# A change to a kernel

A Trainium2 kernel in raw Bass. Each change is traced through the code before it is run; then its result is given, and at the end why.

## The inputs

From the reference program:

~~~python
kernel_name = 'mk_adaln_d2_jaxref_r8_429ca6'
~~~

The reference program's inputs, by name, type and shape:

~~~text
L0_attn_x: float32 [32, 256, 128]
L0_attn_w_q: float32 [128, 128]
L0_attn_w_k: float32 [128, 128]
L0_attn_w_v: float32 [128, 128]
L0_attn_g_q: float32 [8]
L0_attn_g_k: float32 [8]
L0_attn_w_o: float32 [128, 128]
L0_attn_b_o: float32 [128]
L0_attn_gamma: float32 [128]
L0_attn_beta: float32 [128]
L0_ffn_controller: float32 [128, 32, 4]
L0_ffn_f1: float32 [128, 32, 4, 32]
L0_ffn_bias: float32 [32, 4, 32]
L0_ffn_f2: float32 [32, 4, 32, 128]
L0_c: float32 [32, 128]
L0_wmod: float32 [128, 768]
L1_attn_Wq: float32 [128, 128]
L1_attn_bq: float32 [128]
L1_attn_Wk: float32 [128, 128]
L1_attn_bk: float32 [128]
L1_attn_Wv: float32 [128, 128]
L1_attn_bv: float32 [128]
L1_attn_Wo: float32 [128, 128]
L1_attn_bo: float32 [128]
L1_ffn_w1_w: float32 [512, 128]
L1_ffn_w1_s: float32 [512]
L1_ffn_w2_w: float32 [512, 128]
L1_ffn_w2_s: float32 [512]
L1_ffn_h1_w: float32 [512, 512]
L1_ffn_h1_s: float32 [512]
L1_ffn_h2_w: float32 [512, 512]
L1_ffn_h2_s: float32 [512]
L1_ffn_w3_w: float32 [128, 512]
L1_ffn_w3_s: float32 [128]
L1_c: float32 [32, 128]
L1_wmod: float32 [128, 768]
~~~

## The kernel

This version passes the check below. Parts that the changes do not touch are left out, as marked.

~~~python
from contextlib import ExitStack
import numpy as np
import concourse.bass as bass
from concourse import mybir
F32 = mybir.dt.float32
F32R = mybir.dt.float32r
F16 = mybir.dt.float16
BF16 = mybir.dt.bfloat16
I32 = mybir.dt.int32
ALU = mybir.AluOpType
ACT = mybir.ActivationFunctionType
AX = mybir.AxisListType
# ... lines 13 to 17 left out
H = 16
HD = D // H
# ... lines 20 to 228 left out
def attention_0(nc, ctx, dram, sbuf, psum):
# ... lines 230 to 256 left out
    stack = [sb(f"stack{i}", [P, 2, TT * H, 4, HD], F16) for i in range(2)]
# ... lines 258 to 275 left out
    hi_done, lo_done, key_stacked, query_stacked, qT_done, kT_done = map(
        sem, ("hi", "lo", "key_stacked", "query_stacked", "qT", "kT"))
# ... lines 278 to 369 left out
    def part(p, i):
        return stack[p][:, :, :, i, :].rearrange("p k h d -> p (k h) d")
    def normed():
        return qkn[:, :, :, :].rearrange("p k t (h d) -> p (k t h) d", d=HD)
    def run():
        with nc.Block() as block:
# ... lines 376 to 394 left out
            def _(pe):
# ... lines 396 to 420 left out
                def turn_keys(n, p):
                    pe.wait_ge(key_stacked, n + 1)
                    pe.wait_ge(values_done, n + 1)
                    pe.wait_ge(logits_done, up_to(n + 2))
                    for t in range(TT):
                        for g in range(G):
                            last = nc.tensor.transpose(PT16[:, g * T + t * P:g * T + (t + 1) * P],
                                                       stack[p][:, 1, t * H + G * g:t * H + G * (g + 1), :, :].rearrange("p h s d -> p (h s d)"),
                                                       ident16[:, :])
                    last.then_inc(kstack_psum, 1)
                def turn_queries(n, p):
                    pe.wait_ge(kT_done, n + 1)
                    pe.wait_ge(query_stacked, n + 1)
                    for t in range(TT):
                        for g in range(G):
                            last = nc.tensor.transpose(PT16[:, g * T + t * P:g * T + (t + 1) * P],
                                                       stack[p][:, 0, t * H + G * g:t * H + G * (g + 1), :, :].rearrange("p h s d -> p (h s d)"),
# ... lines 438 to 477 left out
                def step(b, p):
                    if isinstance(b, int) and b == -2:
                        pe.wait_ge(wg_done, 2)
                    for pair in range(CHUNKS // 2):
                        if there(b):
                            scores(b, p, 2 * pair)
                            scores(b, p, 2 * pair + 1)
                        if pair == 0:
                            if there(b - 1):
                                heads(b - 1, 1 - p, G - 1)
                            if isinstance(b, int) and b == B:
                                bound_sums(pe)
                            if there(b + 2):
                                project_qk(b + 2)
                            if there(b + 2) or there(b + 1):
                                project_logits_v(b, p)
                        elif there(b):
                            heads(b, p, pair - 1)
                        if pair == 1 and there(b + 1):
                            turn_keys(b + 1, 1 - p)
                        if pair == 2:
                            if there(b + 1):
                                turn_queries(b + 1, 1 - p)
                            if there(b):
                                turn_gates(b, p)
                        if pair == 3:
                            if there(b - 1):
                                project_out(b - 1, 1 - p)
                            if there(b + 3):
                                turn(b + 3)
                every(pe, step)
            @block.scalar
            def _(act):
                def square(n):
                    act.wait_ge(qk_psum, n + 1)
                    wait(act, norm2_done, n)
                    nc.scalar.activation(squares[:, :, :].rearrange("p a d -> p (a d)"), PQ, ACT.Square).then_inc(squares_done, 1)
                def gate(n, p):
                    act.wait_ge(gate_in_done, n + 1)
                    wait(act, gates_done, n)
                    nc.scalar.activation(gate_tanh[:, :, :, :].rearrange("p k t v -> p t k v"),
                                         gate_in[:, :].rearrange("p (t k v) -> p t k v", t=TT, k=2),
                                         ACT.Tanh, scale=0.5 / SPLIT_SCALE).then_inc(gate_tanh_done, 1)
                    wait(act, gates_psum, n - 1)
                    wait(act, values_done, n)
                    act.wait_ge(gate_tanh_done, n + 1)
                    nc.scalar.activation(gate_k[:, :], gate_tanh[:, 1, :, :].rearrange("p t v -> p (t v)"), ACT.Identity,
                                         bias=gate_k_bias, scale=0.375)
                    nc.scalar.activation(gate_q[p][:, :, :].rearrange("p t (v d) -> p (t v) d", d=HD),
                                         gate_tanh[:, 0, :, :].rearrange("p t v -> p (t v)").unsqueeze(2).broadcast_to([P, TT * H, HD]),
                                         ACT.Identity, bias=gate_q_bias, scale=0.1875).then_inc(gates_done, 1)
                def gT_out(n):
                    act.wait_ge(gates_psum, n + 1)
                    wait(act, oT_done, n)
                    nc.scalar.copy(gT[:, :], PG).then_inc(gT_done, 1)
                def prob(b, c):
                    act.wait_ge(scores_ready, b * CHUNKS + (c + 1))
                    wait(act, heads_done, b * G + (c // 2 - 1))
                    nc.scalar.activation(probs[:, c % 4, :, :, 0:T].rearrange("p r k q -> p (r k) q"),
                                         SC[c % 2].rearrange("p (a q) -> p a q", q=T), ACT.Tanh,
                                         bias=tanh_bias, scale=SHARPNESS / SPLIT_SCALE ** 2).then_inc(probs_ready, 1)
                def step(b, p):
                    for c in range(CHUNKS):
                        if there(b):
                            prob(b, c)
                        if c == 0 and there(b + 1):
                            gate(b + 1, 1 - p)
                        if c == 1 and there(b + 2):
                            square(b + 2)
                        if c == 5 and there(b):
                            gT_out(b)
                every(act, step)
            @block.gpsimd
            def _(pool):
                def gate_out(n, p):
                    pool.wait_ge(mod_gate_loaded[p], n * 8 + (16 - 8 * p))
                    wait(pool, projected, n - 1)
                    nc.gpsimd.tensor_tensor(wo_gated[p][:, :], wo[:, :], mod_gate[p][:, 0, :], ALU.mult).then_inc(wo_done, 1)
                    pool.wait_ge(xhat_done, n + 1)
                    nc.gpsimd.tensor_tensor(tiles(n), tiles(n), mod_gate[p][:, 1:2, :].broadcast_to([P, TT, D]),
# ... lines 558 to 566 stand in the diff
                    if fresh:
                        norm_1(pool, b + 3)
                        modulate(pool, b + 3, 1 - p)
                    if there(b):
                        gate_out(b, p)
# ... lines 572 to 578 stand in the diff
            @block.vector
            def _(dve):
                def turned_out(n, p):
                    dve.wait_ge(turned, n + 1)
                    wait(dve, vl_psum, n)
                    nc.vector.tensor_copy(hT[p][:, :], PT[:, 0:T]).then_inc(hT_done, 1)
                    nc.vector.tensor_scalar(xnT[:, :], PT[:, T:2 * T], gammacol[:, :], betacol[:, :], ALU.mult, ALU.add).then_inc(xnT_done, 1)
                def square_sums(n):
                    dve.wait_ge(squares_done, n + 1)
                    wait(dve, newton, n * RSQRT_STEPS)
                    nc.vector.tensor_reduce(norm2[:, :], squares[:, :, :], AX.X, ALU.add).then_inc(norm2_done, 1)
                def newton_step(n, k):
                    if k == 1:
                        dve.wait_ge(norm2_done, n + 1)
                        ins = nc.vector.tensor_scalar(norm2c[:, :], norm2[:, :], NORM_FLOOR, (RSQRT_LEAD * SPLIT_SCALE) ** -2, ALU.max, ALU.mult)
                    else:
                        dve.wait_ge(newton, n * RSQRT_STEPS + (k - 1))
                    if k == 2:
                        ins = nc.vector.tensor_scalar(seed[:, :].bitcast(I32), norm2c[:, :].bitcast(I32), -0.5, RSQRT_MAGIC,
                                                      ALU.mult, ALU.add)
                    if k == 3:
                        ins = nc.vector.tensor_tensor(nw[0][:, :], seed[:, :], seed[:, :], ALU.mult)
                    if k == 4:
                        ins = nc.vector.tensor_tensor(nw[1][:, :], nw[0][:, :], norm2c[:, :], ALU.mult)
                    if k == 5:
                        ins = nc.vector.scalar_tensor_tensor(out=nw[2][:, :], in0=nw[1][:, :], scalar=-10.0 / 3.0, in1=nw[1][:, :],
                                                             op0=ALU.add, op1=ALU.mult)
                    if k == 6:
                        ins = nc.vector.scalar_tensor_tensor(out=nw[3][:, :], in0=nw[2][:, :], scalar=5.0, in1=seed[:, :],
                                                             op0=ALU.add, op1=ALU.mult)
                    if k == 7:
                        ins = nc.vector.tensor_tensor(nw[4][:, :], nw[3][:, :], nw[3][:, :], ALU.mult)
                    if k == 8:
                        ins = nc.vector.scalar_tensor_tensor(out=nw[5][:, :], in0=nw[4][:, :], scalar=-0.5 * RSQRT_LEAD ** 2, in1=norm2c[:, :],
                                                             op0=ALU.mult, op1=ALU.mult)
                    if k == 9:
                        wait(dve, gate_in_done, n)
                        ins = nc.vector.scalar_tensor_tensor(out=rnorm[:, :], in0=nw[5][:, :], scalar=1.5, in1=nw[3][:, :],
                                                             op0=ALU.add, op1=ALU.mult)
                    ins.then_inc(newton, 1)
                def scale(n):
                    dve.wait_ge(newton, n * RSQRT_STEPS + RSQRT_STEPS)
                    wait(dve, lo_done, n)
                    nc.vector.tensor_tensor(qkn[:, :, :, :].rearrange("p k t (h d) -> p t k h d", d=HD),
                                            PQ.rearrange("p (t k h d) -> p t k h d", t=TT, k=2, d=HD),
                                            rnorm[:, :].rearrange("p (t k h) -> p t k h", t=TT, k=2).unsqueeze(4).broadcast_to([P, TT, 2, H, HD]),
                                            ALU.mult).then_inc(qkn_done, 1)
                def split_high(n, p):
                    dve.wait_ge(qkn_done, n + 1)
                    wait(dve, kstack_psum, n - 1)
                    wait(dve, qstack_psum, n - 1)
                    nc.vector.tensor_copy(part(p, 0), normed()).then_inc(hi_done, 1)
                def split_low(n, p):
                    dve.wait_ge(hi_done, n + 1)
                    nc.vector.tensor_tensor(part(p, 1), normed(), part(p, 0), ALU.subtract).then_inc(lo_done, 1)
                def logits_out(n):
                    dve.wait_ge(vl_psum, n + 1)
                    wait(dve, gate_in_done, n)
                    nc.vector.tensor_copy(logits[:, :], PL).then_inc(logits_done, 1)
                def gate_sums(n):
                    dve.wait_ge(newton, n * RSQRT_STEPS + RSQRT_STEPS)
                    dve.wait_ge(logits_done, n + 1)
                    wait(dve, gate_tanh_done, n)
                    def by_value(ap):
                        return ap.rearrange("p (a r g) -> p a r g", a=2 * TT, r=G)
                    nc.vector.tensor_tensor(by_value(gate_in[:, :]), by_value(logits[:, :]),
                                            rnorm[:, :].rearrange("p (a g r) -> p a r g", a=2 * TT, r=G), ALU.mult).then_inc(gate_in_done, 1)
                def values(n, p):
                    dve.wait_ge(vl_psum, n + 2)
                    dve.wait_ge(gates_done, n + 1)
                    wait(dve, heads_done, n * G - G)
                    nc.vector.tensor_tensor(vdiag[p], PV.rearrange("p (a r d) -> p a r d", r=G, d=HD),
                                            gate_k[:, :].rearrange("p (a r) -> p a r", r=G).unsqueeze(3).broadcast_to([P, TT * G, G, HD]),
                                            ALU.mult).then_inc(values_done, 1)
                def keys_out(n, p):
                    dve.wait_ge(kstack_psum, n + 1)
                    wait(dve, scores_ready, n * CHUNKS - CHUNKS)
                    nc.vector.tensor_copy(kT[p][:, :, :].rearrange("p g k -> p (g k)"), PT16).then_inc(kT_done, 1)
                def queries_out(n, p):
                    dve.wait_ge(qstack_psum, n + 1)
                    wait(dve, scores_ready, n * CHUNKS - CHUNKS)
                    nc.vector.tensor_copy(qT[p][:, :, :].rearrange("p g k -> p (g k)"), PT16).then_inc(qT_done, 1)
                def heads_out(n):
                    dve.wait_ge(heads_done, n * G + G)
                    dve.wait_ge(gT_done, n + 1)
                    wait(dve, projected, n)
                    nc.vector.scalar_tensor_tensor(out=oT[:, :], in0=PO[:, 0:T], scalar=PO[:, T:UNIT], in1=gT[:, :],
                                                   op0=ALU.add, op1=ALU.mult).then_inc(oT_done, 1)
                def residual(n):
                    dve.wait_ge(projected, n + 1)
                    dve.wait_ge(x_biased, n + 1)
                    nc.vector.tensor_tensor(tiles(n), tiles(n), PP.rearrange("p (t d) -> p t d", t=TT), ALU.add).then_inc(x_done, 1)
                def step(b, p):
                    older, old, new, next_, turns = there(b - 2), there(b - 1), there(b + 1), there(b + 2), there(b + 3)
                    ahead = turns and not (isinstance(b, int) and b == -3)
                    def newton_of(*ks):
                        if next_:
                            for k in ks:
                                newton_step(b + 2, k)
                    if ahead:
                        stats_1(dve, b + 3)
                    if older:
                        residual(b - 2)
                    if ahead:
                        norm_1a(dve, b + 3)
                    if old:
                        heads_out(b - 1)
                    if new:
                        values(b + 1, 1 - p)
                    if next_:
                        logits_out(b + 2)
                    if ahead:
                        norm_1b(dve, b + 3)
                    if next_:
                        square_sums(b + 2)
                    newton_of(1)
                    if new:
                        keys_out(b + 1, 1 - p)
                    newton_of(2)
                    if ahead:
                        stats_2(dve, b + 3, 0)
                    newton_of(3)
                    if ahead:
                        stats_2(dve, b + 3, 1)
                    newton_of(4)
                    if ahead:
                        norm_2a(dve, b + 3)
                    newton_of(5, 6)
                    if new:
                        queries_out(b + 1, 1 - p)
                    newton_of(7, 8, 9)
                    if ahead:
                        norm_2b(dve, b + 3)
                    if next_:
                        scale(b + 2)
                        gate_sums(b + 2)
                    if turns:
                        turned_out(b + 3, 1 - p)
                    if next_:
                        split_high(b + 2, p)
                        split_low(b + 2, p)
                    if isinstance(b, int) and b == B - 1:
                        bound_squares(dve)
                nc.vector.tensor_tensor(by_gate[:, :, :], wqk[:, :].rearrange("p (k d) -> p k d", k=2), gqk[:, :, :], ALU.mult).then_inc(wg_done, 1)
                dve.wait_ge(wg_done, 1)
                for k in range(2):
                    last = nc.vector.tensor_reduce(wg[:, k, :].rearrange("p (r g) -> p r g", r=G),
                                                   by_gate[:, k, :].rearrange("p (g r d) -> p r g d", g=G, r=G), AX.X, ALU.add)
                last.then_inc(wg_done, 1)
                every(dve, step)
                bound_reduces(dve)
        assert sorted(numbers) == list(range(min(numbers), max(numbers) + 1))
        with nc.Block() as block:
            @block.gpsimd
            def _(pool):
                pool.sem_clear(range(min(numbers), max(numbers) + 1))
    return run, {"load": load, "norm_1": norm_1, "modulate": modulate, "norm_2": norm_2, "stats_1": stats_1, "norm_1a": norm_1a,
                 "norm_1b": norm_1b, "stats_2": stats_2, "norm_2a": norm_2a, "norm_2b": norm_2b}
GT = 32
NE, NS_, NF = 32, 4, 32
SLOTS = NE * NS_
CB_ = 8
NCHUNK = B // CB_
CG = CB_ * T // GT
TG = P // GT
EB = 512 // CG
ROUNDS = NE // EB
HB = 4
def experts_0(nc, ctx, dram, sbuf, psum, following):
    def sem(name):
        return dram["semaphores"].enter_context(nc.semaphore("e_" + name))
    def sb(name, shape, dt=F32):
        return ctx.enter_context(nc.sbuf_tensor("e_" + name, shape, dt))
    X, ident, minus_half, eps = (sbuf[k] for k in ("X", "ident", "minus_half", "eps"))
    ctrl, f1, f2, bias, tie, first_row, piece0 = sbuf["experts"]
    mod_norm = [sb(f"mod_norm{i}", [P, 2, D]) for i in range(HB)]
    gates = sb("gates", [P, CB_, D])
    stats, moments = sb("stats", [P, TT, 6]), sb("moments", [P, TT, 2])
    vareps, rstd = sb("vareps", [P, TT]), sb("rstd", [P, TT])
    centred = sb("centred", [P, TT, D])
    h = [sb(f"h{i}", [P, TT, D]) for i in range(HB)]
    hT_taken = [sb(f"hT_taken{i}", [P, 2 * T]) for i in range(2)]
    best = sb("best", [P, T // GT])
    takenT = sb("takenT", [P, 2 * CB_, T])
    slots = [sb(f"slots{i}", [P, SLOTS * CG]) for i in range(2)]
    inner = [sb(f"inner{i}", [P, EB, CG]) for i in range(2)]
    relued = [sb(f"relued{i}", [P, EB, CG]) for i in range(ROUNDS)]
    givenT = [sb(f"givenT{i}", [P, TG, D]) for i in range(4)]
    delta = [sb(f"delta{i}", [P, TT, D]) for i in range(2)]
    unread = sb("unread", [P, 1])
    pieces = dram["check_pieces"]
    piece = [piece0, sb("piece1", [P, CHECK])]
    piece_r, lost_sums = sb("piece_r", [P, CHECK], F32R), sb("lost_sums", [P, len(pieces)])
    worst, total = sb("worst", [P, 1]), sb("total", [1, 1])
    piece_loaded = [sem(f"piece_loaded{i}") for i in range(2)]
    piece_rounded, piece_compared, piece_summed = map(sem, ("piece_rounded", "piece_compared", "piece_summed"))
    worst_done, worst_turned, total_done = map(sem, ("worst", "worst_turned", "total"))
    tie_parts, part_rows = sb("tie_parts", [P, GT], BF16), sb("part_rows", [P, P], BF16)
    sent = [s[:, :].rearrange("p (s g) -> p s g", g=CG) for s in slots]
    given = [s[:, :].rearrange("p (g s) -> p g s", s=SLOTS) for s in slots]
    bank = [psum[:, 512 * i:512 * (i + 1)] for i in range(8)]
    B_HT, B_TAKEN = bank[0][:, 0:T], bank[0][:, T:2 * T]
    B_SCORE, B_OUT = bank[1][:, 0:T], bank[1][:, T:2 * T]
    B_TURN, B_SLOTS = bank[2:4], bank[4:8]
    w_loaded, mod_loaded, gates_loaded, ties_ready = dram["experts_loaded"], sem("mod_loaded"), sem("gates_loaded"), sem("ties")
    half_psum = sem("half_psum")
    stats_done, moments_done, vareps_done, rstd_done, centred_done, h_done = map(
        sem, ("stats", "moments", "vareps", "rstd", "centred", "h"))
    turned, turned_done, logits_psum, best_done, takenT_done = map(
        sem, ("turned", "turned_done", "logits_psum", "best", "takenT"))
    sent_psum, sent_done, inner_psum, inner_done, relued_done = map(
        sem, ("sent_psum", "sent", "inner_psum", "inner", "relued"))
    given_psum, given_dve, given_act = map(sem, ("given_psum", "given_dve", "given_act"))
    turned_back, givenT_dve, givenT_act, out_psum, delta_done, x_done = map(
        sem, ("turned_back", "givenT_dve", "givenT_act", "out_psum", "delta", "x_done"))
    TB_ = CB_ * TT
    LAG = CB_ + 1
    STEPS = B + LAG + 1
    QUARTERS = range(4, 8)
    PIECE_LAG = 5
    def front(n):
        return 0 <= n < B
    def back(i):
        u = i - LAG
# ... lines 803 to 2066 left out
def ffn_1_opening(nc, ctx, dram, sbuf, psum):
# ... lines 2068 to 2080 left out
    full_done, hi_done, lo_done, psum_done = map(sem, ("full0", "hi0", "lo0", "psum0"))
# ... lines 2082 to 2132 left out
    def low(pool, n):
# ... lines 2134 to 2136 left out
        nc.gpsimd.tensor_tensor(lo[:, 0, :], full[:, 0, :], hi[:, 0, :].bitcast(F32), ALU.subtract).then_inc(lo_done, 1)
# ... lines 2138 to 2153 left out
def ffn_1(nc, ctx, dram, sbuf, psum, split, opening):
# ... lines 2155 to 2173 left out
    hi_done, lo_done = [sem(f"hi{i}") for i in range(4)], [sem(f"lo{i}") for i in range(4)]
# ... lines 2175 to 2188 left out
    def make_low(eng, subtract, layer, n, k):
# ... lines 2190 to 2192 left out
        done = lo_dve if low_on_dve(layer, k) else lo_done
# ... lines 2194 to 2213 left out
    def tensor(pe):
        def value_ready(layer, n, k):
            if split:
                pe.wait_ge(hi_done[layer], n * blocks[layer] + (k + 1))
                pe.wait_ge((lo_dve if low_on_dve(layer, k) else lo_done)[layer], low_count(layer, n, k))
# ... lines 2219 to 2531 left out
def kernel(**inputs):
# ... lines 2533 to 2540 left out
    rope = np.stack([np.concatenate([cos, cos], 1), np.concatenate([-sin, sin], 1)]) * f32(SPLIT_SCALE)
# ... lines 2542 to 2583 left out
~~~

## The check

Each version is built for the chip and then run in the instruction-level simulator with its race detector on. The run must end, and the outputs must be finite and agree with the reference within bounds. A version can fail by a data race, a semaphore race, a deadlock, NaN or inf, wrong values, a read of memory that it has not written, or a refusal by the build. The simulator fills memory that was never written with NaN and refuses most reads of bytes that still belong to an earlier tile.

## Change 1, to the kernel above

~~~diff
--- before.py
+++ after.py
@@ -558,9 +558,8 @@
                                             ALU.add).then_inc(x_biased, 1)
                 def pair_up(dst, src):
                     return nc.gpsimd.tensor_tensor(dst, src, ones16[:, 0:1].unsqueeze(2).unsqueeze(3).broadcast_to([P, TT * H, 2, HD]), ALU.mult)
-                def double(n, p):
+                def double_queries(n, p):
                     pool.wait_ge(lo_done, n + 1)
-                    pair_up(stack[p][:, 1, :, 2:4, :], stack[p][:, 1, :, 0:2, :]).then_inc(key_stacked, 1)
                     pair_up(stack[p][:, 0, :, 3:1:-1, :], stack[p][:, 0, :, 0:2, :]).then_inc(query_stacked, 1)
                 def step(b, p):
                     fresh = there(b + 3) and not (isinstance(b, int) and b == -3)
@@ -572,7 +571,7 @@
                     if fresh:
                         norm_2(pool, b + 3)
                     if there(b + 2):
-                        double(b + 2, p)
+                        double_queries(b + 2, p)
                 nc.gpsimd.memset(ones16[:, :], 1.0).then_inc(ones_set, 1)
                 pool.wait_ge(ones_set, 1)
                 every(pool, step)
~~~

### Trace

1. The diff, in order.
 - Hunk 1: `double` becomes `double_queries`. The line `pair_up(stack[p][:, 1, :, 2:4, :], stack[p][:, 1, :, 0:2, :]).then_inc(key_stacked, 1)` is removed. The wait on `lo_done` and the query line with `query_stacked` stay. Buffer touched: `stack[p]`, key half (index 1), parts 2 and 3. Semaphore touched: `key_stacked`.
 - Hunk 2: the call `double(b + 2, p)` becomes `double_queries(b + 2, p)`. No index changes.

2. Name check. `double_queries` is defined before `step` in the same function and takes `(n, p)`. The call passes two arguments. No printed line still calls `double`. The names resolve.

3. Who increments `key_stacked`? It is created in the map `("hi", "lo", "key_stacked", "query_stacked", "qT", "kT")`. The only printed increment was the removed `.then_inc(key_stacked, 1)`. The vector block is printed whole: `split_high` increments `hi_done`, `split_low` increments `lo_done`, and none of its other functions names `key_stacked`. The scalar block is printed whole: `squares_done`, `gate_tanh_done`, `gates_done`, `gT_done`, `probs_ready`. The pool block, with the diff, gives `wo_done`, `x_biased`, `query_stacked`, `ones_set`. None raises `key_stacked`.

4. Who waits on it? `turn_keys` begins with `pe.wait_ge(key_stacked, n + 1)`. It is unchanged by the diff. At n = 0 it needs 1; at n = 1 it needs 2; at the last n = B - 1 it needs B. With no increment the value stays 0, so the first trip is already unmet.

5. Is `turn_keys` reached? In the tensor `step`, `if pair == 1 and there(b + 1): turn_keys(b + 1, 1 - p)`. With b = -1 this is `turn_keys(0, ...)`. `every(pe, step)` walks from negative b, as `b == -2` is tested, so the call for n = 0 is met on b = -1. The PE queue stops there.

6. Could a left-out line supply the increment? Lines 258 to 369 include the shared helpers `norm_1`, `modulate`, `norm_2`, `stats_1`, which concern the norm of x and were not altered. Lines 376 to 394 open the block, presumably with the DMA queue; the tensor part is lines 396 to 477. An increment there in the passing version would have made the count disagree with `n + 1`: the pool line alone gave exactly one per n, matching the waits 1, 2, ..., B. A second source would let the wait pass early. The printed counts therefore point to a single source.

7. What follows from the stall? With PE held at `key_stacked` ≥ 1, the later lines of `turn_keys(0)` do not issue, so `last.then_inc(kstack_psum, 1)` never comes. The vector queue then reaches `keys_out(0, ...)`, at `dve.wait_ge(kstack_psum, n + 1)`, needing 1, and stops. `kT_done` stays 0, so `turn_queries` could not pass either. ScalarE reaches `prob(0, 0)` with `scores_ready` ≥ 1, which needs PE's scores, and stops. Pool runs on until its own `lo_done` or `projected` waits lack increments.

8. Would anything fail before the stall? The key half's parts 2 and 3 are now unwritten by any printed line: `split_high` writes `part(p, 0)` and `split_low` writes `part(p, 1)`. The transpose in `turn_keys` reads `stack[p][:, 1, t * H + G * g:t * H + G * (g + 1), :, :]`, all four parts, of which parts 2 and 3 would be NaN from unwritten memory. That read stands behind the wait of step 4, so it is not reached. A race with the query pair-up: it touches index 0 only, still behind `lo_done`, and its transposes wait on `query_stacked`; that place is sound.

9. Does the query side lose an order it had through the key line? `pair_up` for queries reads parts 0 and 1 of index 0, written by DVE and covered by `lo_done` ≥ n + 1. It writes parts 3 and 2 through `3:1:-1`, previously read by the transposes of n - 2; `lo_done` follows `split_high`, which waits `qstack_psum` ≥ n - 1. The order holds without the removed line.

10. Weighing. The fault met first, on every schedule, is the wait on `key_stacked` with no printed increment at n = 0; the unwritten key parts lie behind it. The forecast is a hang on the tensor queue, with the vector and scalar queues following. The one reservation is an increment in a left-out line, which the matching counts of step 6 make unlikely.

Verdict before the run: it deadlocks (chance of passing: 2 in 100).

### Result

The version deadlocked.

~~~text
DeadlockException: Deadlock detected!
simulate(): machine quiescent with 9 timeline(s) still parked — deadlock:
  The program has branches, so an instruction said to be still to come may never run.
  Core 0: PE is stuck at I-379 (EventSemaphore, just before kernel.py:427): a0_key_stacked (Sem161) is 0 and must be >= 1. Nothing found on this core adds to it under that name.
  Core 0: ACT is stuck at I-1709 (Activation, kernel.py:536): a0_scores_ready (Sem168) is 0 and must be >= 1. PE I-410 (Matmult, kernel.py:456) would add 1, but comes 27 instructions after I-379, where PE is stuck; 79 more instructions would add to it.
  Core 0: PL is stuck at I-2179 (TensorTensor, kernel.py:312): a0_moments2 (Sem141) is 2 and must be >= 3. DVE I-2547 (BNStatsAggregate, kernel.py:339) would add 1, but comes 10 instructions after I-2532, where DVE is stuck; 7 more instructions would add to it.
  Core 0: SP is stuck at I-224 (EventSemaphore, just before kernel.py:304): a0_h (Sem139) is 3 and must be >= 4. PL I-2197 (TensorTensor, kernel.py:324) would add 1, but comes 11 instructions after I-2179, where PL is stuck; 6 more instructions would add to it.
  Core 0: DVE is stuck at I-2532 (TensorCopy, kernel.py:655): a0_kstack_psum (Sem165) is 0 and must be >= 1. PE I-387 (Matmult, kernel.py:427) would add 1, but comes 8 instructions after I-379,
~~~

## Trying a fix

Steps 3 to 6 found it: PE I-379 needs `a0_key_stacked` ≥ 1 and reads 0. The removed key `pair_up` made the stack and its increment. A repair that keeps the wait on `key_stacked` must supply both; VectorE already writes the split parts, leaving Pool the queries. The message is cut in its DVE line.

~~~diff
--- before.py
+++ after.py
@@ -631,4 +631,7 @@
                     dve.wait_ge(hi_done, n + 1)
                     nc.vector.tensor_tensor(part(p, 1), normed(), part(p, 0), ALU.subtract).then_inc(lo_done, 1)
+                def double_keys(n, p):
+                    dve.wait_ge(lo_done, n + 1)
+                    nc.vector.tensor_copy(stack[p][:, 1, :, 2:4, :], stack[p][:, 1, :, 0:2, :]).then_inc(key_stacked, 1)
                 def logits_out(n):
                     dve.wait_ge(vl_psum, n + 1)
@@ -717,4 +720,5 @@
                         split_high(b + 2, p)
                         split_low(b + 2, p)
+                        double_keys(b + 2, p)
                     if isinstance(b, int) and b == B - 1:
                         bound_squares(dve)
~~~

The copy gives one `key_stacked` increment per n and fills key parts 2 and 3 after `lo_done`. `split_high` already waits for `kstack_psum` of n - 2, so overwriting is ordered, and Pool touches only the query half. `keys_out(n)` orders each later increment behind the PE wait. No memory is added. What remains is a build refusal of the copy's pattern or an unprinted dependence on Pool's old order, both unlikely. Chance of passing: 91 in 100.

The patched version passed the check.

The run confirms that VectorE can take over the key doubling: the count and key parts 2 and 3 are both supplied, though the patched version was not run on a chip. The patch cures the fault and keeps the change's purpose, Pool doubling queries alone. The key copy now stands in the vector queue. Putting the removed pool line back would also supply both things, but it would undo the change.

## Why change 1 failed

A wait for at least a count needs an instruction that raises its semaphore that far. The rule comes from the code and the message. Before the change, the pool's key line protected `turn_keys`: it wrote the doubled parts and raised `key_stacked` once per n.

A chip would hang too: the code holds no increment to meet the wait, and the Trainium skill's page on debugging hangs lists unsatisfiable semaphore waits as a cause of kernel hangs.

The trace in hindsight. The forecast was right. Steps 3 to 5 decided it. Step 6 rested on left-out lines and on a guess at their content; the message settles that doubt, finding nothing that adds to the semaphore.

Step 7 is false where it says "Pool runs on until its own `lo_done` or `projected` waits lack increments": Pool stopped at I-2179 on `a0_moments2`, 2 where 3 was needed, behind the stuck DVE.

The second fault of step 8, key parts 2 and 3 left unwritten, was not reached in the run, so the run does not show its NaN. The patched version does not have it, since `double_keys` writes those parts.

To carry over. When a change removes an instruction that carries a `then_inc`, look for every remaining wait on that semaphore and for another instruction that raises it, and check who now writes the bytes the removed instruction wrote.
